# A change to a kernel

A Trainium2 kernel in Tile. Each change is traced through the code before it is run; then its result is given, and at the end why.

## The inputs

From the reference program:

~~~python
kernel_name = 'mk_gnn_resnorm_d4_gnn_r16_8f65f5'
~~~

The reference program's inputs, by name, type and shape:

~~~text
x: float32 [6250, 256]
src: int32 [106250]
dst: int32 [106250]
edge_type_16: int32 [106250]
edge_type_32: int32 [106250]
edge_weight1: float32 [106250, 1]
L0_gnn_W_l: float32 [256, 256]
L0_gnn_b_l: float32 [256]
L0_gnn_W_r: float32 [256, 256]
L0_gnn_gamma: float32 [256]
L0_gnn_beta: float32 [256]
L1_gnn_relvectors: float32 [16, 256]
L1_gnn_w_ih: float32 [768, 256]
L1_gnn_w_hh: float32 [768, 256]
L1_gnn_b_ih: float32 [768]
L1_gnn_b_hh: float32 [768]
L2_gnn_bases: float32 [8, 256, 256]
L2_gnn_w_comp: float32 [32, 8]
L3_gnn_W_qkv: float32 [256, 768]
L3_gnn_W_o: float32 [256, 256]
L3_gnn_ln1_g: float32 [256]
L3_gnn_ln1_b: float32 [256]
L3_gnn_W_i: float32 [256, 1024]
L3_gnn_W_out2: float32 [1024, 256]
L3_gnn_ln2_g: float32 [256]
L3_gnn_ln2_b: float32 [256]
~~~

## The kernel

This version passes the check below. Parts that the changes do not touch are left out, as marked.

~~~python
from contextlib import ExitStack
import numpy as np
import concourse.bass as bass
import concourse.tile as tile
from concourse import mybir
from concourse._compat import with_exitstack
F32 = mybir.dt.float32
F32R = mybir.dt.float32r
BF16 = mybir.dt.bfloat16
I32 = mybir.dt.int32
AF = mybir.ActivationFunctionType
ALU = mybir.AluOpType
# ... lines 13 to 16 left out
PSUM = bass.MemoryType.PSUM
DRAM = bass.MemoryType.DRAM
N, D, E = 6250, 256, 106250
NP = N + 128
K = 16
LB = 43
STEP = 128 * K - LB
G = -(-E // STEP)
NSORT = 1 << 17
OWN = K - 1
G0 = 5
# ... lines 28 to 35 stand in the diff
class _Gnn:
    def __init__(self, ctx, tc, a):
        self.ctx, self.tc, self.nc, self.a = ctx, tc, tc.nc, a
    def setup(self):
        nc, a = self.nc, self.a
        cp = self.cp = self.ctx.enter_context(self.tc.tile_pool(name="const", bufs=1))
        dp = self.ctx.enter_context(self.tc.tile_pool(name="dram", bufs=1, space=DRAM))
        self.t1 = dp.tile([N + G * 128, 2 * D], F32, name="t1")
        self.t2 = dp.tile([NP, D], F32, name="t2")
        self.kv = dp.tile([NP, 2 * D], F32, name="kv")
# ... lines 46 to 51 stand in the diff
        self.own_cf = dp.tile([G, 128, 8], F32, name="own_cf")
        xs = self.xstack = ExitStack()
        ep = self.ep = xs.enter_context(self.tc.tile_pool(name="early", bufs=1, side="right"))
# ... lines 55 to 59 left out
        ngi = self.ngi = cp.tile([128, G + 1], I32, name="ngi")
        nc.scalar.dma_start(ngi, _bc(a["ng"]))
        rel = self.rel0 = ep.tile([128, G0, K], F32, name="rel0")
        iof = self.iof = cp.tile([128, 128], F32, name="iof")
# ... lines 64 to 66 left out
        self.ident = cp.tile([128, 128], F32, name="ident")
# ... lines 68 to 71 left out
        raw = cp.tile([128, G + 1], F32, name="raw")
# ... lines 73 to 79 left out
        with self.tc.tile_pool(name="setup", bufs=1) as sp:
# ... lines 81 to 84 left out
        rows = self.rows = cp.tile([128, G], I32, name="rows")
        with self.tc.tile_pool(name="setup2", bufs=1) as sp:
# ... lines 87 to 90 left out
            nc.vector.tensor_tensor(rf, rf, df, ALU.subtract)
            nc.vector.tensor_tensor(rf, rf, self.msk, ALU.mult)
            nc.vector.tensor_tensor(rf, rf, df, ALU.add)
            nc.vector.tensor_copy(rows, rf)
        xs = self.stack1 = ExitStack()
        self.w1 = xs.enter_context(self.tc.tile_pool(name="w1", bufs=1))
        self.typ = self.w1.tile([128, G, K], F32, name="typ")
        xs = self.gstack = ExitStack()
        xp = xs.enter_context(self.tc.tile_pool(name="own", bufs=1))
        self.carried = xp.tile([128, G, K, 2], F32, name="carried")
        self.own = xp.tile([128, G, 2], F32, name="own")
# ... lines 102 to 108 stand in the diff
        self.ones = cp.tile([128, 1], F32, name="ones")
        nc.vector.memset(self.ones, 1.0)
# ... lines 111 to 114 left out
    def clear(self, g):
        nc = self.nc
        n = NP // G + 1
        r0 = g * n
        n = min(n, NP - r0)
        for t in (self.t1, self.t2, self.kv, self.xq):
            for c in range(0, t.shape[1], 2 * D):
                w = min(2 * D, t.shape[1] - c)
                nc.sync.dma_start(t[r0:r0 + n, c:c + w], self.z[0:n, 0:w])
        if g == 0:
            nc.sync.dma_start(self.a["out"][N:NP], self.z[:, 0:D])
    def node0(self, g):
        return self.nc.values_load(self.ngi[0:1, g:g + 1], engines=SP, min_val=0, max_val=N,
                                   skip_runtime_bounds_check_because=CHECKED)
    def gather(self, out, table, idx):
        return self.nc.gpsimd.indirect_dma_start(out=out, out_offset=None, in_=table,
                                                 in_offset=bass.IndirectOffsetOnAxis(ap=idx, axis=0))
    def norm_stats(self, pool, y, eps):
        nc = self.nc
        n = y.shape[0]
        st = pool.tile([128, 6], F32, name="st")[0:n]
        nc.vector.bn_stats(st, y)
        mv = pool.tile([128, 2], F32, name="mv")[0:n]
# ... lines 138 to 143 left out
    def eps(self, v):
        if self._eps is None:
            self._eps = {}
        if v not in self._eps:
            t = self.cp.tile([128, 1], F32, name=f"eps{len(self._eps)}")
            self.nc.vector.memset(t, v)
            self._eps[v] = t
        return self._eps[v]
    def layer0(self, background):
# ... lines 153 to 155 left out
        with ExitStack() as ctx:
            pool = lambda n, b, **k: ctx.enter_context(tc.tile_pool(name=n, bufs=b, **k))
            wp, sp, wk, sm = pool("l0w", 1), pool("l0s", 16), pool("l0k", 3), pool("l0m", 4)
# ... lines 159 to 171 left out
            st6 = wp.tile([128, 2, G, 6], F32, name="st6")
            weights = self.weights1(ps)
            c = 0
            for g in range(G):
# ... lines 176 to 183 left out
                for j in range(K):
                    t = ring[c % RING]
                    c += 1
                    if j < OWN or early:
                        self.gather(t[:, 0:D], a["x"], src[:, g, j:j + 1])
                        S = sp.tile([128, 128], F32, name="S")
# ... lines 190 to 202 left out
                            pv = ps.tile([128, 2], F32, name="po")
                        S = sp.tile([128, 128], F32, name="S")
# ... lines 205 to 217 left out
                pt = ps.tile([128, 2, 128], F32, name="pt")
# ... lines 219 to 222 left out
                po = ps.tile([128, D], F32, name="po")
# ... lines 224 to 238 left out
                pu = ps.tile([128, 2, 128], F32, name="pt")
# ... lines 240 to 253 left out
            with tc.tile_pool(name="ownp", bufs=1) as op:
# ... lines 255 to 264 left out
            A, B = (self.w1.tile([128, 2], F32, name=n) for n in "AB")
# ... lines 266 to 284 left out
        pt = ps.tile([128, 2, 128], F32, name="pt")[0:G, 0]
# ... lines 286 to 289 left out
    def close_up(self, pp):
# ... lines 291 to 293 left out
        with self.tc.tile_pool(name="close", bufs=1, side="right") as sp:
# ... lines 295 to 297 left out
                def load(name, dt=I32, w=WD + 2):
                    v = tile_(name, dt, w)
                    nc.sync.dma_start(v, a[name][t, 0:n])
                    return v
# ... lines 302 to 315 left out
                sh, n1, m, P = tile_("sh"), tile_("n1", F32, WD + 1), tile_("m"), tile_("P")
# ... lines 317 to 350 left out
                def turned(out, v, add=None):
                    pt = pp.tile([128, 4, 128], F32, name="pt")[:, :, 0:n]
                    for j in range(4):
                        nc.tensor.transpose(pt[:, j], v[:, 128 * j:128 * j + 128], self.ident[0:n, 0:n])
                    out = out[:, GB * t:GB * t + n // 4].rearrange("p g (q j) -> p j g q", j=4)
                    pt = pt.rearrange("p j (g q) -> p j g q", q=4)
                    if add:
                        V.tensor_scalar(out, pt, add, None, ALU.add)
                    elif out.dtype == I32:
                        V.tensor_copy(out, pt)
                    else:
                        nc.scalar.copy(out, pt)
# ... lines 363 to 393 left out
        mv = pool.tile([128, 2, 2], F32, name="mvb")
        for h in range(2):
            nc.vector.bn_aggr(mv[:, h], st6[:, h, 0:g + 1].rearrange("p g t -> p (g t)"))
        half = 64.0 * (g + 1)
# ... lines 398 to 406 left out
    def activate(self):
# ... lines 408 to 414 left out
        with ExitStack() as ctx:
            pool = lambda n, b, **k: ctx.enter_context(tc.tile_pool(name=n, bufs=b, **k))
            wk, sm, ps = pool("l0k2", 3, reuse_waits="tile"), pool("l0m2", 6), pool("l0p2", 4, space=PSUM)
# ... lines 418 to 424 left out
            def turn(q):
                pt[q] = [ps.tile([128, 2, D], F32, name=f"pt{i}") for i in range(2)]
                for i in range(size(q)):
                    p = pt[q][i // 2][:, i % 2]
                    nc.tensor.matmul(p, self.ident, xs[q][:, i], start=True, stop=False)
                    for h in range(2):
                        nc.tensor.matmul(p[:, h * 128:(h + 1) * 128], rT[q][:, h, i], self.ident, start=False, stop=h == 1)
            def stats(q):
                mv[q] = sm.tile([128, B3, 2], F32, name="mvs")
                st = sm.tile([128, B3, 6], F32, name="st")
# ... lines 435 to 438 left out
            def root(q):
                nc.scalar.activation(mv[q][:, 0:size(q), 1], mv[q][:, 0:size(q), 1], AF.Sqrt, bias=self.eps(1e-5))
            def shift(q):
                n = size(q)
                nc.vector.reciprocal(mv[q][:, 0:n, 1], mv[q][:, 0:n, 1])
                nc.vector.scalar_tensor_tensor(mv[q][:, 0:n, 0], mv[q][:, 0:n, 0], -1.0, mv[q][:, 0:n, 1], ALU.mult, ALU.mult)
# ... lines 445 to 452 left out
                hl[q] = wk.tile([128, B3, 2, D], F32R, name="hl")
# ... lines 454 to 473 left out
        wp = self.w1
# ... lines 475 to 490 left out
                pr = ps.tile([128, D], F32, name="po")[0:16]
# ... lines 492 to 502 left out
        load = self.weights2()
# ... lines 504 to 531 left out
                S = sp.tile([128, 128], F32R, name="S")
# ... lines 533 to 549 left out
            def rows(g):
                nr = self.node0(g)
                hl = hls[g] = wk.tile([128, 2, D], F32, name="hl", bufs=3)
                ld = nc.sync.dma_start(hl.rearrange("p h d -> p (h d)"), self.t1[bass.ds(nr, 128), :])
                if g == 0:
                    after_rows(ld.ins)
                for _ in range(6):
                    yield
                h_ = wk.tile([128, D], F32, name="h_", bufs=3)
                nc.vector.tensor_tensor(h_, hl[:, 0], hl[:, 1], ALU.add)
                own[g] = nr, h_
# ... lines 561 to 570 left out
                pt = ps.tile([128, 4, 128], F32, name="pt")
# ... lines 572 to 575 left out
                T = wk.tile([128, 4, 128], F32, name="T")
# ... lines 577 to 609 left out
                st = sm.tile([128, 6], F32, name="st6")
                nc.vector.bn_stats(st, y)
                mv = sm.tile([128, 2], F32, name="mv")
# ... lines 613 to 642 left out
        st = self.stack2 = ExitStack()
        wp = st.enter_context(tc.tile_pool(name="w2", bufs=1, side="right"))
# ... lines 645 to 649 left out
        def load(pool):
            for b in range(8):
                self.split(pool, bases[:, :, b], a["bases"][b].rearrange("(h p) o -> p h o", p=128))
                yield
            for c in range(0, 3 * D, D):
                self.split(pool, Wqkv[:, :, :, c:c + D], a["Wqkv"].rearrange("(h p) o -> p h o", p=128)[:, :, c:c + D])
                yield
            nc.sync.dma_start(b2, _bc(a["ln2"][1:2]))
            wc = pool.tile([96, 8], F32, name="wc")
            for i in range(3):
                nc.sync.dma_start(wc[32 * i:32 * i + 32], a["wcomp"])
            for i in range(3):
                part = slice(32 * i, 32 * i + 32)
                nc.vector.tensor_copy(wc3[part], wc[part])
                for _ in range(i):
                    nc.vector.tensor_tensor(wc[part], wc[part], wc3[part], ALU.subtract)
                    nc.vector.tensor_copy(wc3[part], wc[part])
            yield
        return load
    def split(self, pool, out, src):
        nc = self.nc
        raw = pool.tile([128, 2, D], F32, name="raw", bufs=1)
        nc.sync.dma_start(raw, src)
        nc.scalar.copy(out[:, 0], raw)
        nc.vector.tensor_tensor(out[:, 1], raw, out[:, 0].bitcast(F32), ALU.subtract)
    def windows(self, pp):
# ... lines 676 to 678 left out
        with self.tc.tile_pool(name="winp", bufs=1) as sp:
# ... lines 680 to 683 left out
                pt = pp.tile([128, 4, 128], F32, name="pt").rearrange("p a b -> p (a b)")[:, 0:(g1 - g0) * K]
# ... lines 685 to 690 left out
    def layer2(self):
        nc, tc, a = self.nc, self.tc, self.a
        load = self.weights3()
        with ExitStack() as ctx:
# ... lines 695 to 710 left out
            def at(step, rank, f, *args):
                plan.setdefault(step, []).append((rank, f, args))
            class Group:
# ... lines 714 to 813 left out
                def combine(o, q):
                    if q == 0:
                        o.po = ps.tile([128, D], F32, name="po")
# ... lines 817 to 819 left out
                def stats(o, i):
                    if i == 0:
                        o.y = wk.tile([128, D], F32, name="y")
                        nc.vector.scalar_tensor_tensor(o.y, o.po, 0.0, o.x, ALU.max, ALU.add)
                        o.st = sm.tile([128, 6], F32, name="st")
                        nc.vector.bn_stats(o.st, o.y)
                    elif i == 1:
                        o.mv = sm.tile([128, 2], F32, name="mv")
# ... lines 828 to 830 left out
                def norm(o):
# ... lines 832 to 834 left out
                    o.xq = wk.tile([128, 4, D], F32, name="xq")
                    nc.scalar.activation(o.xq[:, 0], o.y, AF.Identity, bias=mv[:, 0:1], scale=mv[:, 1:2])
                def turn(o):
                    o.pt = ps.tile([128, 2, 128], F32, name="pt")
                    for h in range(2):
                        nc.tensor.transpose(o.pt[:, h], o.xq[:, 0, h * 128:(h + 1) * 128], self_.ident)
                    o.T = wk.tile([128, 2, 2, 128], F32R, name="T")
                    nc.scalar.copy(o.T[:, 0], o.pt)
                    nc.vector.tensor_tensor(o.xq[:, 1], o.xq[:, 0], b2, ALU.add)
                def turn_low(o):
                    nc.vector.tensor_tensor(o.T[:, 1], o.pt, o.T[:, 0].bitcast(F32), ALU.subtract)
                def project(o, i):
                    if i == 0:
                        o.pk = ps.tile([128, 2 * D], F32, name="pk")
                    for c in range(2 * i, 2 * i + 2):
                        h, i, j = small[c]
                        nc.tensor.matmul(o.pk, o.T[:, i, h], Wqkv[:, j, h, D:], start=c == 0, stop=c == 5)
                def query(o, i):
                    if i == 0:
                        o.pq = ps.tile([128, D], F32, name="pt")
                    for c in range(3 * i, 3 * i + 3):
                        h, i, j = small[c]
                        nc.tensor.matmul(o.pq, o.T[:, i, h], Wqkv[:, j, h, 0:D], start=c == 0, stop=c == 5)
                def store_kv(o):
                    kv = wk.tile([128, 2 * D], F32, name="kv")
                    nc.scalar.copy(kv, o.pk)
                    nc.sync.dma_start(self_.kv[bass.ds(o.row, 128), :], kv)
                    o.qh = o.xq[:, 2:4].bitcast(F32R)
                    nc.scalar.copy(o.qh[:, 0], o.pq)
                def store_xq(o):
                    nc.vector.tensor_tensor(o.qh[:, 1], o.pq, o.xq[:, 2], ALU.subtract)
                    nc.sync.dma_start(self_.xq[bass.ds(o.row, 128), :], o.xq.rearrange("p h d -> p (h d)"))
            self_ = self
# ... lines 868 to 874 stand in the diff
                    f(*args)
    def sort(self):
        nc, tc, a = self.nc, self.tc, self.a
        W = NSORT // 128
        with ExitStack() as ctx:
# ... lines 880 to 884 left out
            sp = ctx.enter_context(tc.tile_pool(name="sort", bufs=1, side="right"))
# ... lines 886 to 891 left out
            pi = sp.tile([128, 1], I32, name="pi")
# ... lines 893 to 899 left out
            turn = sp.tile([128, 7], F32, name="turn")
# ... lines 901 to 912 left out
            def transpose():
                for q in range(W // 512):
                    pt = pp.tile([128, 4, 128], F32, name="pt")
                    for i in range(4):
                        nc.tensor.transpose(pt[:, i], buf[cur][:, (4 * q + i) * 128:(4 * q + i + 1) * 128], self.ident)
                    nc.scalar.copy(buf[1 - cur][:, q * 512:(q + 1) * 512], pt.rearrange("p a b -> p (a b)"))
# ... lines 919 to 958 left out
    def by_source(self, buf, pp):
        nc, tc = self.nc, self.tc
        cp = self.cp
# ... lines 962 to 967 left out
        at = lambda off, ap: bass.AP(tensor=keys.tensor, offset=keys.offset + off, ap=ap)
        with tc.tile_pool(name="bysrc", bufs=1) as sp:
# ... lines 970 to 972 left out
            nk = sp.tile([128, G], I32, name="nk")
# ... lines 974 to 983 left out
            n3 = self.n3 = cp.tile([128, G + 1], F32, name="n3")
# ... lines 985 to 1003 left out
                pt = pp.tile([128, 4, 128], F32, name="pt")[0:G, 0]
# ... lines 1005 to 1023 left out
    def pickers(self, g, ps, wk):
        nc = self.nc
        sts = []
        for q in range(6):
# ... lines 1028 to 1031 left out
                        sts.append(wk.tile([128, 2, 4, 128], BF16, name="st", bufs=6))
# ... lines 1033 to 1036 left out
            if q > 1:
                st, n4 = sts[q - 2], min(4, K - 4 * (q - 2))
# ... lines 1039 to 1042 left out
                nc.sync.dma_start(self.pick[g * 4 + q - 2][:, :, 0:n4], st[:, :, 0:n4])
            yield
    def weights3(self):
        nc, tc, a = self.nc, self.tc, self.a
        self.stack3 = ExitStack()
        wp = self.stack3.enter_context(tc.tile_pool(name="l3w", bufs=1))
        def load():
            Wo = wp.tile([128, 2, D], F32, name="Wo")
            nc.sync.dma_start(Wo, a["Wo"].rearrange("(h p) o -> p h o", p=128))
            ln1 = wp.tile([128, 2, 2], F32, name="ln1")
            nc.sync.dma_start(ln1, a["ln1"])
# ... lines 1054 to 1063 stand in the diff
                yield
            steps, carry = [], []
            for i in range(2):
                steps.append(wp.tile([128, 8 * K + 1], F32, name=f"steps{i}"))
# ... lines 1068 to 1087 stand in the diff
            ctx.enter_context(tc.manual_schedule(engines=ORDERED | {mybir.EngineType.Pool}))
            plan = {}
            def at(step, rank, f, *args):
                plan.setdefault(step, []).append((rank, f, args))
            class Group:
                def __init__(o, g):
                    o.g, o.t, o.st, o.ST, o.S, o.vw, o.pq, o.pr = g, {}, {}, {}, {}, {}, {}, {}
                    s = K * g
                    for j in range(K):
                        at(s + j - AHEAD, 0, o.fetch, j)
                        at(s + j * 4 // 5 + 33, 3, o.add, j)
                    for q in range(NQ):
# ... lines 1100 to 1104 left out
                        at(s + (31, 34, 36, 37)[q], 4, o.scale, q)
# ... lines 1106 to 1112 left out
                    at(s + 25, 6, o.back)
                    at(s + 27, 1, o.weigh)
# ... lines 1115 to 1155 stand in the diff
                        o.row = nc.values_load(self_.n3i[0:1, g:g + 1], engines=SP, min_val=0, max_val=N,
                                               skip_runtime_bounds_check_because=CHECKED)
                        Q = wk.tile([128, 2, D], F32, name="Q", bufs=2)
                        nc.sync.dma_start(Q.rearrange("p h d -> p (h d)"), self_.xq[bass.ds(o.row, 128), 2 * D:])
                        o.Q = Q.bitcast(F32R)
                        o.s = wk.tile([128, 8, K], F32, name="s", bufs=3)
                    if j % 4 == 0:
                        o.t[q] = gp.tile([128, 4, 2, D], F32, name="t")
                    self_.gather(o.t[q][:, j % 4].rearrange("p h d -> p (h d)"), self_.kv[0:N], self_.idx3[:, g, j:j + 1])
                def sources(o, q):
# ... lines 1166 to 1172 stand in the diff
                    for j in range(p, min(p + 2, K)):
                        for h in range(2):
                            nc.tensor.matmul(pq[:, j - p], o.ST[j // 4][:, j % 4], o.Q[:, h], start=h == 0, stop=h == 1)
                def multiply(o, p):
# ... lines 1177 to 1180 left out
                    nc.vector.tensor_tensor(o.pr[q][:, i:i + n], o.pq.pop(p)[:, 0:n], o.t[q][:, i:i + n, 0], ALU.mult)
# ... lines 1182 to 1191 left out
                def scan(o):
                    st, s = steps[o.g % 2], o.s
# ... lines 1194 to 1197 left out
                def up(o):
                    pl = o.pl = ps.tile([128, 512], F32, name="pl")
# ... lines 1200 to 1212 left out
                def weigh(o):
# ... lines 1214 to 1220 left out
                    nc.vector.tensor_tensor(s, s, m, ALU.subtract)
                def exp(o):
                    nc.scalar.activation(o.s, o.s, AF.Exp, scale=1.0 / 32.0 ** 0.5)
                    o.weights(0)
                def weights(o, q):
                    n = size(q)
                    vw = o.vw[q] = wk.tile([128, 4, D + 8], F32, name="vw", bufs=3)
                    nc.scalar.copy(vw[:, 0:n, D:], o.s[:, :, 4 * q:4 * q + n].rearrange("p h j -> p j h"))
                def pick(o, q):
# ... lines 1230 to 1236 stand in the diff
                    if q:
                        o.weights(q)
# ... lines 1239 to 1241 left out
                    e.tensor_tensor(vw[:, 0:n, 0:D].rearrange("p j (h d) -> p j h d", h=8),
                                            o.t[q][:, 0:n, 1].rearrange("p j (h d) -> p j h d", h=8),
                                            w[:, :, :, None].to_broadcast([128, n, 8, 32]), ALU.mult)
                def add(o, j):
                    if j == 0:
                        o.pa = ps.tile([128, D + 8], F32, name="pa")
# ... lines 1248 to 1255 stand in the diff
                        nc.vector.reciprocal(o.dn, o.dn)
# ... lines 1257 to 1335 stand in the diff
    def note(self, col, v, op=ALU.max):
        self.nc.vector.tensor_reduce(self.bad[0:v.shape[0], col:col + 1], v, AX.XY if len(v.shape) == 3 else AX.X, ALU.max)
    def check_destinations(self):
        nc, tc = self.nc, self.tc
        W = NSORT // 128
        with tc.tile_pool(name="chk", bufs=1) as sp:
# ... lines 1342 to 1362 left out
            self.note(7, v)
    def check_sources(self):
        nc, tc = self.nc, self.tc
        with tc.tile_pool(name="chk3", bufs=1) as sp:
            c = sp.tile([128, G], F32, name="c")
            nc.vector.tensor_tensor(c, self.n3[:, 1:], self.n3[:, 0:G], ALU.subtract)
            nc.vector.tensor_scalar(c, c, 128.0, None, ALU.is_gt)
            self.note(8, c)
# ... lines 1371 to 1376 stand in the diff
            nc.vector.tensor_scalar(self.bad, self.bad, 0.0, None, ALU.max)
            pv = pp.tile([NBAD, 1], F32, name="pv")
            nc.tensor.matmul(pv, self.bad, self.ones, start=True, stop=True)
            col = sp.tile([NBAD, 1], F32, name="col")
            nc.vector.tensor_copy(col, pv)
            pr = pp.tile([1, NBAD], F32, name="pr")
            nc.tensor.transpose(pr, col, self.ident[0:NBAD, 0:NBAD])
            one = sp.tile([1, 1], F32, name="one")
            nc.vector.tensor_reduce(one, pr, AX.X, ALU.add)
            self.verdict_i = self.cp.tile([1, 1], I32, name="verdict")
            nc.vector.tensor_copy(self.verdict_i, one)
        return nc.values_load(self.verdict_i, min_val=0, max_val=1 << 20, skip_runtime_bounds_check_because="a count")
    def general(self):
# ... lines 1390 to 1395 left out
        with ExitStack() as ctx:
            pool = lambda n, b, **k: ctx.enter_context(tc.tile_pool(name=n, bufs=b, **k))
            wp, wk, ps = pool("gw", 1), pool("gk", 1), pool("gp", 1, space=PSUM)
            dp = pool("gd", 1, space=DRAM)
# ... lines 1400 to 1406 left out
            def load(name, src, shape, **k):
                t = wp.tile(shape, F32, name=name)
                nc.sync.dma_start(t, src)
                return t
# ... lines 1411 to 1416 left out
            def chunk(i, key):
# ... lines 1418 to 1423 left out
                pt = ps.tile([128, 128], F32, name="pt")
                nc.tensor.transpose(pt, kb, self.ident)
                M = wk.tile([128, 128], F32, name="M")
# ... lines 1427 to 1434 left out
                row = wk.tile([128, 1], I32, name="row")
# ... lines 1436 to 1459 left out
            def rows(name, table, i, n, w):
                t = wk.tile([128, w], F32, name=name)
                nc.sync.dma_start(t[0:n], table[bass.ds(i, n), :])
                return t
            def turned(name, v, n):
                w = v.shape[1] // 128
                t = wk.tile([128, w, 128], F32, name=name)
                for h in range(w):
                    pt = ps.tile([128, 128], F32, name="pt")
                    nc.tensor.transpose(pt[:, 0:n], v[0:n, h * 128:(h + 1) * 128], self.ident[0:n, 0:n])
                    nc.vector.tensor_copy(t[:, h, 0:n], pt[:, 0:n])
                return t
# ... lines 1472 to 1499 left out
                po = ps.tile([128, D], F32, name="po")
# ... lines 1501 to 1517 left out
                po = ps.tile([128, D], F32, name="po")
# ... lines 1519 to 1559 left out
                        po = ps.tile([128, D], F32, name="po")
# ... lines 1561 to 1594 left out
                po = ps.tile([128, D], F32, name="po")
# ... lines 1596 to 1603 left out
                    pc = ps.tile([128, D], F32, name="po")
# ... lines 1605 to 1624 left out
                    pt = ps.tile([128, 128], F32, name="pt")
# ... lines 1626 to 1645 left out
            def last(i, n):
                g = rows("g264", accs[D + 8], i, n, D + 8)
                x = rows("x", xs[2], i, n, D)
                d = wk.tile([128, 8], F32, name="s8")
                nc.vector.tensor_scalar(d[0:n], g[0:n, D:], 1e-30, None, ALU.max)
                nc.vector.reciprocal(d[0:n], d[0:n])
                o = wk.tile([128, D], F32, name="o")
                nc.vector.tensor_tensor(heads(o)[0:n], heads(g[:, 0:D])[0:n], d[0:n, :, None].to_broadcast([n, 8, 32]), ALU.mult)
                oT = turned("gT", o, n)
                po = ps.tile([128, D], F32, name="po")
                product(po, list(zip(two(oT), two(Wo))), n)
                p = wk.tile([128, D], F32, name="sq")
                nc.vector.tensor_tensor(p[0:n], po[0:n], x[0:n], ALU.add)
                norm(p, n, 1e-12)
                nc.vector.tensor_tensor(p[0:n], p[0:n], lns[0][0:n], ALU.mult)
                nc.vector.tensor_tensor(p[0:n], p[0:n], lns[1][0:n], ALU.add)
                pT = turned("xT", p, n)
                u = wk.tile([128, 1024], F32, name="u1024")
                for c in range(4):
                    pi = ps.tile([128, D], F32, name="po")
                    product(pi, [(pT[:, k], Wi[:, k, c * D:(c + 1) * D]) for k in range(2)], n)
                    nc.scalar.activation(u[0:n, c * D:(c + 1) * D], pi[0:n], AF.Gelu)
                uT = turned("zT", u, n)
                po = ps.tile([128, D], F32, name="po")
                product(po, list(zip(two(uT), two(Wu))), n)
                y = wk.tile([128, D], F32, name="y")
                nc.vector.tensor_tensor(y[0:n], po[0:n], p[0:n], ALU.add)
                norm(y, n, 1e-12)
                nc.vector.tensor_tensor(y[0:n], y[0:n], lns[2][0:n], ALU.mult)
                nc.vector.tensor_tensor(y[0:n], y[0:n], lns[3][0:n], ALU.add)
                nc.vector.tensor_tensor(y[0:n], y[0:n], x[0:n], ALU.add)
                norm(y, n, 1e-5)
                nc.sync.dma_start(a["out"][bass.ds(i, n), :], y[0:n])
# ... lines 1679 to 1746 left out
        at = STEP * np.arange(2 * GB)[:, None] + (0 if same else WQ) * np.arange(4)[None]
# ... lines 1748 to 1802 left out
~~~

## The check

Each version is built for the chip and then run in the instruction-level simulator with its race detector on. The run must end, and the outputs must be finite and agree with the reference within bounds. A version can fail by a data race, a semaphore race, a deadlock, NaN or inf, wrong values, a read of memory that it has not written, or a refusal by the build. The simulator fills memory that was never written with NaN and refuses most reads of bytes that still belong to an earlier tile. Tile gives a tile its slot at its first write; tiles of one tag take their slots in the order in which the code first writes them, while other ready work may be reordered; a deadlock over slots is found when the kernel is built. The race detector takes semaphore waits and drains, with what follows from them, as order. Queue order serves between TensorE's matmuls and transposes, except in the row-tile case below; on another engine it does not order a compute instruction's write after an earlier compute instruction's read, whatever the distance. It also counts as data races, when nothing orders them, two engines on one PSUM bank and 32-partition quadrant, reads included; two matmuls from different row tiles of one tiling mode into one bank and quadrant; and two Pool instructions in which different Q7 cores both read or both write the same 16 partitions, the cores being counted from each operand's start partition. A wait on an engine's compute instruction covers its earlier compute instructions. Most reads of SBUF or PSUM bytes last written under another tensor's name are refused, padding included.

## Change 1, to the kernel above

~~~diff
--- before.py
+++ after.py
@@ -28,8 +28,11 @@
 GB = -(-G // 2)
 WQ = 128 * K // 4
 WD = WQ + LB + 128
-NBAD = 10
+NBAD = 11
+RB = 250
+RH = RB // 2
 BIG = 1.0e30
+READY = [min(G - 1, (RB * (b + 1) + 30) * E // (N * STEP)) for b in range(N // RB)]
 CHECKED = "clamped or a node number"
 def _bc(ap, p=128):
     return bass.AP(tensor=ap.tensor, offset=ap.offset, ap=[[0, p]] + [list(s) for s in ap.ap[1:]])
@@ -46,6 +49,7 @@
         self.xq = dp.tile([NP, 4 * D], F32, name="xq")
         self.lanes = dp.tile([G, 4, 128], F32, name="lanes")
         self.pick = dp.tile([G * 4, 128, 2, 4, 128], BF16, name="pick")
+        self.att = dp.tile([NP, D], F32, name="att")
         self.keys = dp.tile([1, LB + NSORT], F32, name="keys")
         self.types = dp.tile([4 * G, WQ], BF16, name="types")
         self.own_types = dp.tile([G, 128], BF16, name="own_types")
@@ -102,7 +106,7 @@
         self.xp = xs.enter_context(self.tc.tile_pool(name="xp", bufs=4))
         self.residuals = {}
         self.xg = xs.enter_context(self.tc.tile_pool(name="xg", bufs=1)).tile([128, G, D], F32, name="xg")
-        self.z = cp.tile([128, 2 * D], F32, name="z")
+        self.z = xp.tile([128, 2 * D], F32, name="z")
         nc.vector.memset(self.z, 0.0)
         self.bad = cp.tile([128, NBAD], F32, name="bad")
         nc.vector.memset(self.bad, 0.0)
@@ -868,7 +872,7 @@
             terms = [(h, b, i, j) for i, js in ((0, (0, 1)), (1, (0,))) for h in range(2) for b in range(8) for j in js]
             small = [(h, i, j) for i, j in ((0, 0), (0, 1), (1, 0)) for h in range(2)]
             groups = [Group(g) for g in range(G)]
-            for i in range(8):
+            for i in range(6):
                 at(OWN * (4 + i) + 11, 9, next, load, None)
             for step in sorted(plan):
                 for _, f, args in sorted(plan[step], key=lambda e: e[0]):
@@ -1054,10 +1058,6 @@
             g2 = wp.tile([128, D], F32, name="g2")
             nc.sync.dma_start(g2, _bc(a["ln2"][0:1]))
             yield
-            Wi = wp.tile([128, 2, 1024], F32, name="Wi")
-            for h in range(2):
-                nc.sync.dma_start(Wi[:, h], a["Wi"][128 * h:128 * h + 128])
-                yield
             Wu = wp.tile([128, 8, D], F32, name="Wu")
             for h in range(0, 8, 4):
                 nc.sync.dma_start(Wu[:, h:h + 4], a["Wu"].rearrange("(h p) o -> p h o", p=128)[:, h:h + 4])
@@ -1068,20 +1068,20 @@
                 nc.vector.memset(steps[i][:, 8 * K:], -BIG)
                 carry.append(wp.tile([8, 2, 128], F32, name=f"carry{i}"))
                 nc.vector.memset(carry[i], -BIG)
-            self.w3 = Wo, Wi, Wu, ln1, g2, steps, carry
+            self.w3 = Wo, Wu, ln1, g2, steps, carry
             yield
         return load()
     def layer3(self):
         nc, tc, a = self.nc, self.tc, self.a
         NQ = -(-K // 4)
-        AHEAD = 8
+        AHEAD = 6
         self.eps(1e-12)
         with ExitStack() as ctx:
             pool = lambda n, b, **k: ctx.enter_context(tc.tile_pool(name=n, bufs=b, reuse_waits="tile", **k))
             wk, sm, nk = pool("l3k", 2), pool("l3m", 3), pool("l3n", 2)
-            gp = pool("l3g", 11)
+            gp = pool("l3g", 10)
             ps = pool("l3p", 1, space=PSUM)
-            Wo, Wi, Wu, ln1, g2, steps, carry = self.w3
+            Wo, Wu, ln1, g2, steps, carry = self.w3
             flat = lambda v: v.rearrange("p h j -> p (h j)")
             heads = lambda v: v.rearrange("p (h d) -> p h d", h=8)
             size = lambda q: min(4, K - 4 * q)
@@ -1115,41 +1115,7 @@
                     at(s + 28, 6, o.exp)
                     for i in range(3):
                         at(s + 47 + i // 2, (2, 4.5, 1)[i], o.divide, i)
-                    at(s + 50, 4, o.turn_att)
-                    at(s + 52, 4, o.project)
-                    left = G - 1 - g
-                    e = s + K * left
-                    last = lambda n, *v: e + v[left] if left < len(v) else s + n
-                    at(last(54, 53), 0, o.residual)
-                    st = last(56, 53)
-                    for i in range(2):
-                        at(st, 2 + i, o.stats, i)
-                    at(last(60, 54), 7, o.root, 1e-12)
-                    ce = last(64, 55)
-                    at(ce, 4.5, o.center, 0)
-                    at(ce + 1, 1, o.center, 1)
-                    at(last(66, 57), 4, o.turn_pre)
-                    wi, n = last(69, 59, 55), 4 if left < 2 else 2
-                    for c in range(0, 8, n):
-                        at(wi + c, 4, o.widen, c, n)
-                    na = last(75, 66, 60)
-                    for c in range(9):
-                        at(na + (c // 2 if left < 2 else c), 4, o.narrow, c)
-                    st = last(87, 72, 66, 52)
-                    for i in range(2):
-                        at(st, 3 * i, o.stats, i)
-                    at(last(92, 73, 73, 54), 7, o.root, 1e-12)
-                    se = last(99, 75, 75, 59, 49)
-                    for i in range(3):
-                        at(se, 2 + 1.5 * i, o.second, i)
-                    st = last(102, 76, 76, 60, 51)
-                    for i in range(2):
-                        at(st, 2.5 + i, o.stats, i)
-                    at(last(108, 77, 77, 73, 54), 7, o.root, 1e-5)
-                    sh = last(112, 78, 78, 75, 58)
-                    for i in range(2):
-                        at(sh, 2.5 + 1.5 * i, o.shift, i)
-                    at(last(114, 79, 79, 76, 60), 6, o.store)
+                    at(s + 49, 1, o.store)
                 def fetch(o, j):
                     g, q = o.g, j // 4
                     if j == 0:
@@ -1166,7 +1132,7 @@
                     o.st[q] = wk.tile([128, 4, 128], BF16, name="st", bufs=3)
                     nc.sync.dma_start(o.st[q][:, 0:size(q)], self_.pick[o.g * 4 + q][:, 1, 0:size(q)])
                 def turn(o, q):
-                    o.ST[q] = wk.tile([128, 4, 128], F32R, name="ST", bufs=4)
+                    o.ST[q] = wk.tile([128, 4, 128], F32R, name="ST", bufs=3)
                     nc.scalar.copy(o.ST[q][:, 0:size(q)], o.st[q][:, 0:size(q)])
                 def query(o, p):
                     pq = o.pq[p] = ps.tile([128, 2, D], F32, name="pq", bufs=3)
@@ -1230,7 +1196,7 @@
                     o.st[q] = wk.tile([128, 4, 128], BF16, name="sb", bufs=3)
                     nc.sync.dma_start(o.st[q][:, 0:size(q)], self_.pick[o.g * 4 + q][:, 0, 0:size(q)])
                 def spread(o, q):
-                    o.S[q] = wk.tile([128, 4, 128], F32, name="S", bufs=4)
+                    o.S[q] = wk.tile([128, 4, 128], F32, name="S", bufs=3)
                     nc.scalar.copy(o.S[q][:, 0:size(q)], o.st[q][:, 0:size(q)])
                 def scale(o, q):
                     n = size(q)
@@ -1248,8 +1214,6 @@
                     nc.tensor.matmul(o.pa, o.S[j // 4][:, j % 4], o.vw[j // 4][:, j % 4], start=j == 0, stop=j == K - 1)
                 def divide(o, i):
                     if i == 0:
-                        o.x = nk.tile([128, D], F32, name="x")
-                        nc.sync.dma_start(o.x, self_.xq[bass.ds(o.row, 128), 0:D])
                         o.dn = sm.tile([128, 8], F32, name="dn")
                         nc.vector.tensor_scalar(o.dn, o.pa[:, D:], 1e-30, None, ALU.max)
                     elif i == 1:
@@ -1257,79 +1221,160 @@
                     else:
                         o.att = nk.tile([128, D], F32, name="att")
                         nc.vector.tensor_tensor(heads(o.att), heads(o.pa[:, 0:D]), o.dn[:, :, None].to_broadcast([128, 8, 32]), ALU.mult)
+                def store(o):
+                    nc.sync.dma_start(self_.att[bass.ds(o.row, 128), :], o.att)
+            class Block:
+                def __init__(o, b):
+                    o.b = b
+                    ready = [K * g + 49 for g in READY]
+                    pace = K * G / len(READY)
+                    t = max(ready[b], round(pace * b + max(r - pace * i for i, r in enumerate(ready[:-2]))))
+                    if b == len(READY) - 1:
+                        t = ready[b]
+                    ending = b > len(READY) - 4
+                    turn = lambda t: t if ending else t + (12 - t) % K
+                    per = 2 if ending else 1
+                    at(t, 0, o.load)
+                    at(t + 3, 4, o.turn_att)
+                    for i in range(4):
+                        at(t + 4 + i // per, 4, o.project, i)
+                    t += 7 if ending else 9
+                    at(t, 3, o.residual)
+                    for i in range(2):
+                        at(t + 1 + i // per, 3, o.stats, i)
+                    t = turn(t + (2 if ending else 3))
+                    wait = 2 if ending else 4
+                    at(t, 7, o.root, 1e-12)
+                    t += wait
+                    at(t, 4, o.shift)
+                    at(t, 7, o.center)
+                    t += wait // 2
+                    at(t, 4, o.turn_pre)
+                    t += wait // 2
+                    at(t, 4, o.split)
+                    for i in range(12):
+                        at(t + 1 + i // per, 4, o.widen, i)
+                    t += 5 if ending else 10
+                    for i in range(2):
+                        for c in range(9):
+                            at(t + (9 * i + c) // per, 4, o.narrow, i, c)
+                    t += 9 if ending else 18
+                    at(t, 7, o.copy)
+                    for i in range(2):
+                        at(t + 1 + i, 3, o.stats, i)
+                    t = turn(t + 3)
+                    at(t, 7, o.root, 1e-12)
+                    t += wait
+                    at(t, 4, o.shift)
+                    at(t, 7, o.center)
+                    for i in range(2):
+                        at(t + 2 + i, 3, o.second, i)
+                    for i in range(2):
+                        at(t + 4 + i, 3, o.stats, i)
+                    t = turn(t + 6)
+                    at(t, 7, o.root, 1e-5)
+                    t += wait
+                    at(t, 4, o.shift)
+                    at(t, 7, o.center)
+                    at(t + 1, 6, o.store)
+                def rows(o, table):
+                    return table[RB * o.b:RB * o.b + RB].rearrange("(i p) d -> p i d", i=2)
+                def load(o):
+                    o.att = nk.tile([RH, 2, D], F32, name="rows", bufs=1)
+                    nc.sync.dma_start(o.att, o.rows(self_.att))
+                    o.x = nk.tile([RH, 2, D], F32, name="x", bufs=1)
+                    nc.sync.dma_start(o.x, o.rows(self_.xq[:, 0:D]))
+                def turned(o, v):
+                    pt = ps.tile([128, 2, RB], F32, name="pt")
+                    for h in range(2):
+                        for i in range(2):
+                            nc.tensor.transpose(pt[:, h, i * RH:i * RH + RH], v[:, i, h * 128:(h + 1) * 128], self_.ident[0:RH, 0:RH])
+                    return pt
                 def turn_att(o):
-                    pt = ps.tile([128, 2, 128], F32, name="pt")
-                    for h in range(2):
-                        nc.tensor.transpose(pt[:, h], o.att[:, h * 128:(h + 1) * 128], self_.ident)
-                    o.T = nk.tile([128, 2, 128], F32, name="T")
-                    nc.scalar.copy(o.T, pt)
-                def project(o):
-                    o.po = ps.tile([128, D], F32, name="pt")
-                    for h in range(2):
-                        nc.tensor.matmul(o.po, o.T[:, h], Wo[:, h], start=h == 0, stop=h == 1)
+                    o.T = nk.tile([128, 2, RB], F32, name="T", bufs=1)
+                    nc.scalar.copy(o.T, o.turned(o.att))
+                def project(o, c):
+                    i, h = c // 2, c % 2
+                    if c == 0:
+                        o.po = ps.tile([128, 2, D], F32, name="pt")[0:RH]
+                    nc.tensor.matmul(o.po[:, i], o.T[:, h, i * RH:i * RH + RH], Wo[:, h], start=h == 0, stop=h == 1)
                 def residual(o):
-                    o.y = nk.tile([128, D], F32, name="y")
+                    o.y = nk.tile([RH, 2, D], F32, name="y", bufs=1)
                     nc.vector.tensor_tensor(o.y, o.po, o.x, ALU.add)
                 def stats(o, i):
                     if i == 0:
-                        o.six = sm.tile([128, 6], F32, name="st6")
-                        nc.vector.bn_stats(o.six, o.y)
+                        o.six = sm.tile([RH, 2, 6], F32, name="st6")
+                        o.mv = sm.tile([RH, 2, 2], F32, name="mv", bufs=8)
+                    nc.vector.bn_stats(o.six[:, i], o.y[:, i])
+                    nc.vector.bn_aggr(o.mv[:, i], o.six[:, i])
+                def root(o, e):
+                    nc.scalar.activation(o.mv[:, :, 1], o.mv[:, :, 1], AF.Sqrt, bias=self_.eps(e)[0:RH])
+                def shift(o):
+                    m, r = o.mv[:, :, 0], o.mv[:, :, 1]
+                    nc.vector.reciprocal(r, r)
+                    nc.vector.scalar_tensor_tensor(m, m, -1.0, r, ALU.mult, ALU.mult)
+                def center(o):
+                    for i in range(2):
+                        nc.scalar.activation(o.y[:, i], o.y[:, i], AF.Identity, bias=o.mv[:, i, 0:1], scale=o.mv[:, i, 1:2])
+                def turn_pre(o):
+                    o.pre = nk.tile([128, 2, RB], F32, name="pre", bufs=1)
+                    o.hl = nk.tile([128, 2, 2, RB], F32R, name="hl", bufs=1)
+                    pt = o.turned(o.y)
+                    for h in range(2):
+                        nc.scalar.activation(o.pre[:, h], pt[:, h], AF.Identity, bias=ln1[:, h, 1:2], scale=ln1[:, h, 0:1])
+                    nc.scalar.copy(o.hl[:, 0], o.pre)
+                def split(o):
+                    nc.vector.tensor_tensor(o.hl[:, 1], o.pre, o.hl[:, 0].bitcast(F32), ALU.subtract)
+                def widen(o, n):
+                    c, n = n // 3 * 2, n % 3
+                    if c + n == 0:
+                        o.u = nk.tile([128, 8, RB], F32, name="u", bufs=1)
+                    if n == 0:
+                        o.pi = ps.tile([128, 2, RB], F32, name="pi")
+                    for k in range(4 * n, 4 * n + 4):
+                        i, (h, j, l) = c + k // 6, small[k % 6]
+                        nc.tensor.matmul(o.pi[:, k // 6], Wi[:, j, h, i * 128:(i + 1) * 128], o.hl[:, l, h],
+                                         start=k % 6 == 0, stop=k % 6 == 5)
+                    if n == 2:
+                        nc.scalar.activation(o.u[:, c:c + 2], o.pi, AF.Gelu)
+                def narrow(o, i, c):
+                    half = slice(i * RH, i * RH + RH)
+                    if i + c == 0:
+                        o.pu = ps.tile([128, 2, D], F32, name="pu")[0:RH]
+                        for k in range(4):
+                            h = slice(k // 2 * 128, k // 2 * 128 + 128)
+                            nc.tensor.matmul(o.pu[:, k % 2, h], o.pre[:, k // 2, k % 2 * RH:k % 2 * RH + RH], self_.ident,
+                                             start=k == 0, stop=False)
+                    elif c:
+                        nc.tensor.matmul(o.pu[:, i], o.u[:, c - 1, half], Wu[:, c - 1], start=False, stop=i * c == 8)
+                def copy(o):
+                    o.y = nk.tile([RH, 2, D], F32, name="y2")
+                    nc.scalar.copy(o.y, o.pu)
+                    o.x = nk.tile([RH, 2, D], F32, name="xb")
+                    nc.sync.dma_start(o.x, o.rows(self_.xq[:, D:2 * D]))
+                def second(o, i):
+                    if i == 0:
+                        nc.vector.tensor_tensor(o.y, o.y, g2[0:RH, None, :].to_broadcast([RH, 2, D]), ALU.mult)
                     else:
-                        o.mv = sm.tile([128, 2], F32, name="mv", bufs=8)
-                        nc.vector.bn_aggr(o.mv, o.six)
-                def root(o, e):
-                    nc.scalar.activation(o.mv[:, 1:2], o.mv[:, 1:2], AF.Sqrt, bias=self_.eps(e))
-                def center(o, i):
-                    if i == 0:
-                        return nc.vector.reciprocal(o.mv[:, 1:2], o.mv[:, 1:2])
-                    nc.vector.tensor_scalar(o.y, o.y, o.mv[:, 0:1], o.mv[:, 1:2], ALU.subtract, ALU.mult)
-                def turn_pre(o):
-                    pre = o.pre = nk.tile([128, 2, 128], F32, name="pre")
-                    pt = ps.tile([128, 512], F32, name="pl")[:, 0:256].rearrange("p (h n) -> p h n", h=2)
-                    for h in range(2):
-                        nc.tensor.transpose(pt[:, h], o.y[:, h * 128:(h + 1) * 128], self_.ident)
-                    for h in range(2):
-                        nc.scalar.activation(pre[:, h], pt[:, h], AF.Identity, bias=ln1[:, h, 1:2], scale=ln1[:, h, 0:1])
-                def widen(o, c, n):
-                    if c == 0:
-                        o.u = nk.tile([128, 8, 128], F32, name="u")
-                    if n == 2:
-                        pi = ps.tile([128, 2, 128], F32, name="pi")
-                    else:
-                        pi = ps.tile([128, 2, D], F32, name="pq", bufs=3).rearrange("p i (j n) -> p (i j) n", j=2)
-                    for i in range(n):
-                        for h in range(2):
-                            nc.tensor.matmul(pi[:, i], Wi[:, h, (c + i) * 128:(c + i + 1) * 128], o.pre[:, h],
-                                             start=h == 0, stop=h == 1)
-                    nc.scalar.activation(o.u[:, c:c + n], pi, AF.Gelu)
-                def narrow(o, c):
-                    if c == 0:
-                        o.po = ps.tile([128, D], F32, name="pu")
-                    if c < 8:
-                        return nc.tensor.matmul(o.po, o.u[:, c], Wu[:, c], start=c == 0, stop=False)
-                    for h in range(2):
-                        nc.tensor.matmul(o.po[:, h * 128:(h + 1) * 128], o.pre[:, h], self_.ident, start=False, stop=h == 1)
-                    o.y = nk.tile([128, D], F32, name="y2", bufs=3)
-                    nc.scalar.copy(o.y, o.po)
-                    o.x = nk.tile([128, D], F32, name="xb")
-                    nc.sync.dma_start(o.x, self_.xq[bass.ds(o.row, 128), D:2 * D])
-                def second(o, i):
-                    v, mv = o.y, o.mv
-                    if i == 0:
-                        nc.vector.scalar_tensor_tensor(v, v, mv[:, 0:1], g2, ALU.subtract, ALU.mult)
-                    elif i == 1:
-                        nc.vector.reciprocal(mv[:, 1:2], mv[:, 1:2])
-                    else:
-                        nc.vector.scalar_tensor_tensor(v, v, mv[:, 1:2], o.x, ALU.mult, ALU.add)
-                def shift(o, i):
-                    if i == 0:
-                        return nc.vector.reciprocal(o.mv[:, 1:2], o.mv[:, 1:2])
-                    nc.vector.scalar_tensor_tensor(o.mv[:, 0:1], o.mv[:, 0:1], -1.0, o.mv[:, 1:2], ALU.mult, ALU.mult)
+                        nc.vector.tensor_tensor(o.y, o.y, o.x, ALU.add)
                 def store(o):
-                    nc.scalar.activation(o.y, o.y, AF.Identity, bias=o.mv[:, 0:1], scale=o.mv[:, 1:2])
-                    nc.sync.dma_start(a["out"][bass.ds(o.row, 128), :], o.y)
+                    nc.sync.dma_start(o.rows(a["out"]), o.y)
+            wp = pool("l3v", 1)
+            Wi = wp.tile([128, 2, 2, 1024], F32R, name="Wi")
+            raw = nk.tile([128, 8, RB], F32, name="u", bufs=1).rearrange("p c n -> p (c n)")[:, 0:512]
+            def load(i):
+                nc.sync.dma_start(raw, a["Wi"][128 * (i // 2):128 * (i // 2) + 128, i % 2 * 512:i % 2 * 512 + 512])
+            def split(i):
+                at = lambda j: Wi[:, j, i // 2, i % 2 * 512:i % 2 * 512 + 512]
+                nc.scalar.copy(at(0), raw)
+                nc.vector.tensor_tensor(at(1), raw, at(0).bitcast(F32), ALU.subtract)
+            for i in range(4):
+                at(40 + 8 * i, 0, load, i)
+                at(46 + 8 * i, 4, split, i)
+            small = [(h, i, j) for i, j in ((0, 0), (0, 1), (1, 0)) for h in range(2)]
             self_ = self
             groups = [Group(g) for g in range(G)]
+            blocks = [Block(b) for b in range(len(READY))]
             for step in sorted(plan):
                 for _, f, args in sorted(plan[step], key=lambda e: e[0]):
                     f(*args)
@@ -1371,6 +1416,9 @@
             l = sp.tile([1, G], F32, name="l")
             nc.vector.tensor_scalar(l, self.rel3[0:1, :, 0], 0.0, None, ALU.is_equal)
             self.note(9, l)
+            for b, g in enumerate(READY):
+                nc.vector.tensor_scalar(l[:, b:b + 1], self.n3[0:1, g + 1:g + 2], float(RB * (b + 1)), None, ALU.is_lt)
+            self.note(10, l[:, 0:len(READY)])
     def verdict(self):
         nc, tc = self.nc, self.tc
         with tc.tile_pool(name="ver", bufs=1) as sp, tc.tile_pool(name="verp", bufs=1, space=PSUM) as pp:
~~~

### Trace

1. The hunks, in order.
 - Constants: NBAD 10→11; RB=250, RH=125; READY holds 25 group numbers.
 - DRAM tile `att` [NP, D] is new.
 - `z` moves from pool `const` to local `xp`, the pool "own".
 - Layer 2 makes 6 `next` calls instead of 8.
 - `weights3` drops Wi from the tuple.
 - `layer3`: AHEAD 8→6, `l3g` 11→10.
 - Group: the tail after `divide` is replaced by `store` into `att` at `s + 49`, rank 1.
 - ST and S: bufs 4→3.
 - `divide` no longer loads x.
 - New class Block: loads `att` and `xq`, does the whole tail on [125, 2, 256] tiles, PSUM tags pt, pi, pu, and stores to `out`.
 - Wi is rebuilt in `l3v` as F32R high and low, through a raw tile of tag u.
 - `check_sources` gains column 10.

2. Constants. E/N = 17, STEP = 2048 − 43 = 2005, G = 53. READY[b] = min(52, (4250(b+1)+510)//2005): b=0 gives 2, b=14 gives 32, b=22 gives 98260//2005 = 49, b=23 gives 51, b=24 gives 52. Column 10 of `bad` fits NBAD 11, and `l` has 53 columns for 25 writes. It checks that n3[READY+1] reaches 250(b+1), so group READY[b] itself may own needed rows.

3. `z`: `xp` is assigned two lines above, within the same method, and the memset writes it at once. It now dies with `gstack`. Its readers are in `clear`; where `clear` is called and where `gstack` closes are left out. No fault is shown.

4. `weights3` yields: one after g2, two in the Wu loop, one at the end, so 4. Six calls with `next, load, None` exhaust it, and `self.w3` is set. The seven-name unpack became six on both sides.

5. `l3g` with 10 slots: t[0] is first written at s−6 and last read by `scale` at s+31; tiles begin at s−6, −2, 2, …, 30, which is ten. The eleventh starts at s+34, after that. t[1] lives from s−2 to s+34, again ten, the next at s+38. It holds. The lines that set the ST and S lifetimes are partly left out.

6. PSUM: pq 3, pl, pa, pt, pi, pu one each: eight banks. `pt` [128,2,250] is 2000 bytes, `po` [128,2,256] is 2048; each is one bank. In `narrow`, only k=0 has `start`. As the Trainium skill's PSUM page states, that clears the bank's bits in the quadrants written, so k=1..3 overwrite their own disjoint columns and later products add. `project` and `widen` finish one group before the next starts. These close.

7. Operands: VectorE and ScalarE read PSUM and write SBUF; each VectorE instruction has one PSUM tensor at most (`residual`: po in PSUM, x in SBUF). All start at partition 0. Wi's `raw` uses 512 of 2000 words per partition and is written by `load` before `split` (40+8i before 46+8i). The four reuses end at step 70, before the first block's u.

8. Block timing. pace = 848/25 = 33.92. The maximum of r − pace·i over b=0..22 is at b=22: 833 − 746.24 = 86.76. So t is 87 for b=0 (ready 81), 562 for b=14 (ready 561), 799 for b=21, 833 for b=22 (ready exactly 833), 867 for b=23 (ready 865). For b=24 the code sets `t = ready[b]` = 16·52+49 = 881.

9. Do single-buffered tags collide? b=21: turn_pre 818, widen 821–832, narrow 830–847, copy 848. b=22: turn_pre 845, first Gelu into u at 848, narrow from 851. b=23: turn_pre 879, narrow 885–893, copy 894. b=24: turn_att 884, residual 888, turn_pre 893, first Gelu at 896, narrow from 899. Every earlier tile's last reader is emitted before the successor's first write. No slot cycle is visible.

10. Who writes `att` before each load reads it? The writer is `at(s + 49, 1, o.store)`, with s = 16g. The reader is `at(t, 0, o.load)`. The emission loop is `for _, f, args in sorted(plan[step], key=lambda e: e[0])`, so rank 0 goes before rank 1. Where t equals ready[b], the block's load is emitted ahead of the store of group READY[b]. For b=0 the step is 87 against 81, so the store comes first. For b=14 it is 562 against 561. For b=22 both are at 833: the load comes first. For b=24 both are at 881: the load comes first.

11. Does that matter for b=22? Its rows are 5500–5749. Group 49 begins near edge 98245, about node 5779 at the average degree 17, so group 48, stored at 817, probably covers them. This case probably closes by the 30-node margin.

12. For b=24 the rows are 6000–6249 and the min caps READY at 52, so no margin remains. Group 52 begins near edge 104260, about node 6133. Group 51 begins near node 6015 and writes 128 rows, to about 6142, the last few not its own. The rest, about 6143 to 6249, are written by group 52's store alone. Since n3 steps by at most 128, a shortfall of that order exists for any ordinary input.

13. Could anything else fill these rows? `clear` zeroes `(self.t1, self.t2, self.kv, self.xq)`, not `att`; `att` is a name new in this diff, and its only writer is `store`. Dependencies follow emission: the load is traced first, so the later store merely waits for the load (write after read). No wait makes the load follow the store, and there is no race either, because that order is definite.

14. What follows: block 24's load meets NaN in those rows of `att`. From the loaded tile the code's path goes on through `turn_att` on TensorE, `project`, `residual` and the norms to `out`. The verdict's column 10 tests n3 against READY only and sees nothing of this.

15. Weighing. Certain on every schedule: block 24's load, at step 881 rank 0, precedes group 52's store, at step 881 rank 1, and takes never-written rows of `att`. The simulator fills such bytes with NaN, so the fault is met as NaN; an outright refusal as an unwritten read is the near alternative. The `z` lifetime and the SBUF total rest on unseen lines and rank below. Forecast: failure by NaN.

Verdict before the run: it produces NaN or inf (chance of passing: 5 in 100).

### Result

The version produced NaN or inf.

~~~text
NonfiniteError: att_66 has 26880 nan elements, 42%
~~~

## Trying a fix

Steps 10 and 12 of the trace found this fault. The message's `att_66` counts 26880 NaN elements: 105 rows of D = 256, which is 42% of a block's 250 × 256 = 64000. They fit block 24's last rows, owned by group 52, whose `store` is emitted after `o.load`.

~~~diff
--- before.py
+++ after.py
@@ -1235,5 +1235,5 @@
                     turn = lambda t: t if ending else t + (12 - t) % K
                     per = 2 if ending else 1
-                    at(t, 0, o.load)
+                    at(t, 2, o.load)
                     at(t + 3, 4, o.turn_att)
                     for i in range(4):
~~~

At equal steps, 833 and 881, the rank 1 `store` now precedes the rank 2 `load`, so both ties close and the load waits for the group's rows. `turn_att` stays three steps later, and no tile grows or lives longer. The added wait follows emission order, so it closes no cycle. What remains is that the last block never computed on finite rows before: its short ending timetable, the rounded split of Wi or the output bounds could still show a second fault. Chance of passing: 85 in 100.

The patched version passed the check.

The pass confirms the cause and cures it in the simulator's check, though the patched version was not run on a chip. Block 24's load now depends on group 52's `store`. The same line puts block 22's load behind group 49's `store`. The failing run had block 22's load ahead of that store and did not stop there, but it never reached the comparison of outputs. Rank 0 for the group's `store` would also do, since the sort is stable and groups are created first.

## Why change 1 failed

The deciding rule is in the emission loop: steps go in order, and within a step `key=lambda e: e[0]` sorts by rank. Tile then keeps the order in which the code emits two accesses to the same bytes, so a load emitted first never waits for a later store. The former kernel passed `o.att` within its own group and had no such DRAM round trip. On a chip, the load would read stale DRAM for those rows.

The trace in hindsight. The right cause was reached. Steps 10, 12 and 13 hold and decided it. The estimate of rows about 6143 to 6249 is 107 rows, close to the count in the message.

Step 3 is false in one detail: it says that `xp` "is assigned two lines above", but `z` stands six lines below it. Step 13 calls `att` a name new in this diff, but the group's own tile already had `name="att"`; only the DRAM tile is new. In step 12, the limit of 128 on the steps of n3 only caps the shortfall and does not show that one exists. Step 1 is loose: `T`, `pre`, `hl` and `u` are tiles of 128 partitions with `RB` columns, not [125, 2, 256]. The step numbers, READY values and slot counts agree when recomputed.

Steps 3 and 5 leaned on left-out lines, and steps 11 and 12 on average degree. The patched version leaves `z`, the pools and PSUM as the change made them and passes, so the doubts of steps 3 and 5 close for this check. The 105 rows in the message bear out step 12. Step 11 stays an estimate as to values: the failing run got past block 22's load without NaN, but did not reach the comparison of outputs. Step 14's path to `out` was not reached, since the message stops at `att`.

To carry over. When a direct hand-over in a software-pipelined plan becomes a DRAM round trip, compare the step and rank of each load with those of the last store it needs, especially for the final block where the margin is capped away. Filling the buffer with zeros does not replace that order.
